# A change to a kernel

A Trainium2 kernel in raw Bass. Each change is traced through the code before it is run; then its result is given, and at the end why.

## The inputs

From the reference program:

~~~python
kernel_name = 'mk_gnn_preln_d2_gnn_r64_2a3422'
~~~

The reference program's inputs, by name, type and shape:

~~~text
x: float32 [100000, 128]
src: int32 [50000]
dst: int32 [50000]
edge_weight: float32 [50000]
L0_gnn_Ws: float32 [3, 128, 128]
L0_gnn_att_src: float32 [3, 128]
L0_gnn_att_dst: float32 [3, 128]
L0_gnn_bias: float32 [3, 128]
L1_gnn_We0: float32 [256, 128]
L1_gnn_be0: float32 [128]
L1_gnn_Wn0: float32 [256, 128]
L1_gnn_bn0: float32 [128]
L1_gnn_We1: float32 [384, 128]
L1_gnn_be1: float32 [128]
L1_gnn_Wn1: float32 [256, 128]
L1_gnn_bn1: float32 [128]
L1_gnn_We2: float32 [384, 128]
L1_gnn_be2: float32 [128]
L1_gnn_Wn2: float32 [256, 128]
L1_gnn_bn2: float32 [128]
~~~

## The kernel

This version passes the check below. Parts that the changes do not touch are left out, as marked.

~~~python
import numpy as np
import concourse.bass as bass
from concourse import mybir
from contextlib import ExitStack
N = 100000
E = 50000
C = 128
P = 128
U = 4
GE = -(-E // (P * U))
EP = GE * P * U
NB = GE * U * 2
# ... lines 13 to 30 left out
SG = 7
# ... lines 32 to 34 left out
ER, ED = 18, 14
assert W % MW == 0 and C % MW == 0 and WM * (N + 1) < 1 << 24 and MAPP * MAPN == N and TP * TU == TAIL and BP * BJ == NB and BP <= P and (NM - 1) * P * MU + LP * MU == N and LP <= P and GE % SG == 0 and all(sum(n) == GE and min(n) >= 4 for n in SIZES) and sum(NORM_SIZES) == GE
LAYERS = 3
# ... lines 38 to 44 left out
UE = 6
# ... lines 46 to 87 left out
def after(eng, sem, g, back=1):
    if g.i is not None or g.c >= back:
        eng.wait_ge(sem, g.count(1 - back))
def after_dma(eng, sem, g, each=16, since=0):
    if g.i is not None or g.c - since >= g.un:
        eng.wait_ge(sem, g.uses(0, each, since))
def after_dma_of(eng, sems, g, back, each=16, since=0):
    if g.i is not None or g.c - since >= back:
        old = g.before(back)
        eng.wait_ge(sems[old.slot], old.uses(1, each, since))
# ... lines 98 to 110 left out
def build(nc, x, edges, edge_w, dst_rows, src_lookups, bnd_rows, bnd_cols, bnd_numbers, slot_numbers, node_numbers,
# ... lines 112 to 115 left out
    V, S, T, Q = nc.vector, nc.scalar, nc.tensor, nc.gpsimd
# ... lines 117 to 132 left out
    dots = dram("dots", [2, EP])
# ... lines 134 to 139 left out
    with ExitStack() as ctx:
        def sb(name, shape, dt=f32, c=None):
            return (c or ctx).enter_context(nc.sbuf_tensor(name, shape, dt))
        settled = {}
        in_phase = []
        def sem(name):
            in_phase.append(nc.alloc_semaphore(name=name))
            return in_phase[-1]
# ... lines 148 to 152 left out
        def settle(eng):
            if eng.engine not in settled:
                settled[eng.engine] = nc.alloc_semaphore(name=f"settled_{len(settled)}")
            eng.sem_inc(settled[eng.engine], 1)
        def sems(name, n=4):
            return [sem(f"{name}{k}") for k in range(n)]
        banks = [ctx.enter_context(nc.psum_tensor(f"bank{k}", [P, U, P], f32)) for k in range(8)]
        flat_banks = [b[:, :, :].rearrange("p u e -> p (u e)") for b in banks]
# ... lines 161 to 164 left out
        ident = sb("ident", [P, P])
# ... lines 166 to 171 left out
        v_own = sb("v_own", [C, LAYERS, 2])
# ... lines 173 to 179 left out
        s_el = sem("edges_loaded")
# ... lines 181 to 186 left out
        with ExitStack() as c1:
# ... lines 188 to 204 left out
            before = sb("before", [GE, 1], f32, c1)
# ... lines 206 to 234 left out
            with nc.Block() as block:
# ... lines 236 to 354 left out
                def _(pe):
# ... lines 356 to 373 left out
                    T.transpose(banks[4][0:1, 1, 0:GE], all_kept[:, U * P - 1:U * P], ident[0:GE, 0:GE]).then_inc(s_tr, 1)
                    pe.wait_ge(s_dv, mark["opened"])
                    T.transpose(banks[5][0:GE, 0, 0:1], open_first[:, 0:GE], ident[0:1, 0:1]).then_inc(s_tr, 1)
# ... lines 377 to 396 left out
                def _(sp):
                    sp.dma_start(first_numbers[:, :], node_numbers).then_inc(s_nl, 16)
                    sp.dma_start(ident[:, :], eye).then_inc(s_ey, 16)
# ... lines 400 to 423 left out
        def norm_sems(name):
            return {k: sem(f"{name}_{k}") for k in ("stats", "moments", "var", "root", "rstd", "shift", "done")}
# ... lines 426 to 428 left out
        def norm_vector_a(v, z, t, rows, n, p, u):
            for k in range(u):
                last = V.bn_stats(t["st"][0:p, k, :], rows[0:p, k, :])
            last.then_inc(z["stats"], 1)
            v.wait_ge(z["stats"], n)
# ... lines 434 to 439 left out
        def norm_scalar_a(a, z, t, n, p, u):
            a.wait_ge(z["var"], n)
            S.activation(t["sc"][0:p, 1, 0:u], t["sc"][0:p, 0, 0:u], ACT.Sqrt).then_inc(z["root"], 1)
# ... lines 443 to 456 left out
        x_ld = sems("x_loaded", MR)
        norm_step, shifted, done1, done2 = (sem(k) for k in ("norm_step", "norm_shifted", "nodes_normed", "mid_nodes_normed"))
        h_st, g_st, r_st = sems("h_stored", 2), sems("h2_stored", 2), [sems(f"rows_stored{m}_", 2) for m in range(5)]
        d_t0, d_c0, c_t0, c_c0 = (sem(k) for k in ("d_transposed", "d_copied", "c_transposed", "c_copied"))
        d_mm, d_sg, d_ad, d_tr, d_rw = (sems(f"d_{k}", 3) for k in ("product", "gate", "added", "back", "rows"))
        c_mm, c_re, c_tr, c_rw = (sems(f"c_{k}", 3) for k in ("product", "relu", "back", "rows"))
        p_gx, p_rs = (sems(f"p_{k}", UX) for k in ("gathered", "rows_stored"))
        slots_set, p_mp = sem("node_slots_set"), sem("p_mapped")
        with ExitStack() as c2:
# ... lines 466 to 497 left out
            with nc.Block() as block:
                @block.sync
                def _(sp):
                    def load(g):
# ... lines 502 to 506 left out
                    def store(to, of, ready, landed, first=0):
                        def fn(g):
                            sp.wait_ge(ready, g.count())
# ... lines 510 to 561 left out
                def _(pe):
                    def enter(bank, of, ready, copied, made):
                        def fn(g):
                            p = parts(g)
                            pe.wait_ge(ready, g.count())
# ... lines 567 to 612 left out
                def _(a):
                    with nc.allow_non_contiguous_dma("slots of every node, beside its row"):
                        a.dma_start(tables[0][:, C:W], node_slots).then_inc(slots_set, 16)
                    def apply(k_, done, rows, to, landed, entered):
                        def fn(g):
                            p, t = parts(g), scales_of(g, k_)
                            a.wait_ge(shifted, g.c // MG + k_ * LN_LAG // MG + 1)
# ... lines 620 to 629 left out
                    def enter(bank, to, made, copied, used, back):
                        def fn(g):
# ... lines 632 to 634 left out
                            S.activation(to[g][:, :, 0:p], bank[:, :, 0:p], ACT.Copy).then_inc(copied, 1)
# ... lines 636 to 661 left out
                def _(v):
# ... lines 663 to 668 left out
                    def stats(k_, rows, loaded):
# ... lines 670 to 683 left out
                    def scales(g):
# ... lines 685 to 706 left out
                    def newton(g):
# ... lines 708 to 716 left out
                    def shifts(g):
# ... lines 718 to 720 left out
                        V.scalar_tensor_tensor(out=s[3], in0=s[3], scalar=-0.5, in1=s[2], op0=ALU.mult, op1=ALU.mult)\
                         .then_inc(shifted, 1)
# ... lines 723 to 730 left out
                    def stored(g, landed):
                        if g.i is not None or g.c >= 2:
                            v.wait_ge(landed[g.c % 2], g.value(g.c // 2 * 16, UN // 2 * 16))
                    def rows_of(m):
                        def fn(g):
                            p = parts(g)
                            v.wait_ge(d_tr[m], g.count())
                            if m < 2:
                                stored(g, r_st[m])
# ... lines 740 to 745 left out
                    def zrows_of(m):
                        def fn(g):
                            p = parts(g)
                            v.wait_ge(c_tr[m], g.count())
                            stored(g, r_st[2 + m])
# ... lines 751 to 756 left out
                    unrolled(v, GT, [(LAG_P[m] + 1, add(m)) for m in range(3)]
                             + [(1, newton), (0, stats(0, xm, x_ld))]
                             + [(LAG_B[0], rows_of(0)), (1, newton), (LAG_B[1], rows_of(1)), (LAG_B[2], rows_of(2))]
                             + [(16, stats(1, mid, None)), (LAG_ZB[0], zrows_of(0)), (1, newton), (LAG_ZB[1], zrows_of(1)),
                                (1, shifts), (LAG_ZB[2], zrows_of(2)), (0, scales)], UN, (scales, newton, shifts))
# ... lines 762 to 764 left out
        def flat(groups, work):
            work = [([g + lag for g in range(groups)] if isinstance(lag, int) else lag, fn) for lag, fn in work]
            for s in range(1 + max(steps[-1] for steps, _ in work)):
                for steps, fn in work:
                    for g in range(groups):
                        if steps[g] == s:
                            fn(g)
        def ready(eng, sem, n):
            if n > 0:
                eng.wait_ge(sem, n)
        def of_ring(name, n, shape=(P, U, P), dt=f32, c=None):
            return [sb(f"{name}{k}", list(shape), dt, c) for k in range(n)]
        def group_rows(t, g):
            return t[g * P * U:(g + 1) * P * U, :].rearrange("(p u) c -> p u c", p=P)
        def landed(eng, sem, g, each=16):
            eng.wait_ge(sem[g % len(sem)], (g // len(sem) + 1) * each)
        def left(eng, sem, g, each=16):
            if g >= len(sem):
                landed(eng, sem, g - len(sem), each)
        def all_landed(eng, sem, groups, each=16):
            for g in range(max(0, groups - len(sem)), groups):
                landed(eng, sem, g, each)
# ... lines 787 to 814 stand in the diff
                            n_norm[0] += 1
                            ins.then_inc(norm_step, 1)
                        def norm_seen():
                            v.wait_ge(norm_step, n_norm[0])
                        def tiles_of(g):
                            s = g // SG
                            return st[s % 2], [ms[s % 2][:, k, :] for k in range(4)]
                        def stats(g):
                            landed(v, ld, g)
                            for u in range(U):
                                norm(V.bn_stats(st[g // SG % 2][:, g % SG * U + u, :], rows[g % ER][:, u, :]))
                        def scales(g):
                            if g not in ends:
                                return
                            t, (a_, b_, y_, f_) = tiles_of(g)
                            ready(v, done, SG * (g // SG - 1))
# ... lines 831 to 844 left out
                        def newton(g):
                            if g not in ends:
# ... lines 847 to 852 left out
                            norm(V.scalar_tensor_tensor(out=y_, in0=a_, scalar=1.5, in1=y_, op0=ALU.add, op1=ALU.mult))
                            norm_seen()
                        def shifts(g):
                            if g not in ends:
                                return
# ... lines 858 to 868 stand in the diff
                            m, i = ms[g // SG % 2], g % SG * U
                            if g % SG == 0:
# ... lines 871 to 877 stand in the diff
                        def copy(g):
                            a.wait_ge(turned, g + 1)
                            ready(a, dotted, g - 1)
                            S.activation(hT[g % 2][:, :], flat_banks[g % 2], ACT.Copy).then_inc(copied, 1)
                        flat(GE, [(ED, apply), (ED + 1, copy)])
                    @block.tensor
# ... lines 884 to 899 stand in the diff
                            for u in range(U):
                                t = g * U + u
                                ready(q, done, t * (GE - 8) // (FIRST * U))
                                q.indirect_dma_start(
# ... lines 904 to 907 left out
        def gat_pass(l, rows_before, gathered_before):
# ... lines 909 to 913 left out
            ends = [b - 1 for b in begins[1:]]
# ... lines 915 to 923 left out
            scale_at = step_behind(lambda g: ends[block_of[g]] + 10)
            def later(n):
                return [s + n for s in scale_at]
            normal_at = step_behind(lambda g: scale_at[norm_ends[norm_of[g]]] + 9)
            XR, OR = FIRST if l == 0 else SB + 13, 9
            G0 = len(rows_before)
# ... lines 930 to 935 stand in the diff
                                                               ("raw_loaded", XQ)))
            sl, dl = sems(f"g{l}_scalars_loaded", 2), sems(f"g{l}_dots_stored", 2)
            decay_st = sems(f"g{l}_decays_stored", 3)
            pre_ld, pre_v, pre_p, pre_st, far_ld = (sem(f"g{l}_{k}") for k in (
# ... lines 940 to 945 stand in the diff
            rl, ns = sem(f"g{l}_last_marks_loaded"), sems(f"g{l}_norm_rows_stored", 3)
            norm_step, normed = sem(f"g{l}_norm_step"), sem(f"g{l}_normed")
            n_pre, n_seg, n_norm = [0], [0], [0]
            marks = {}
            with ExitStack() as c2:
                xs, xo = rows_before or of_ring(f"g{l}_xs", XR, c=c2), of_ring(f"g{l}_xo", OR, c=c2)
                gb = of_ring(f"g{l}_gb", 4, (P, U * P), c=c2)
                xw, acc = of_ring(f"g{l}_xw", 3, c=c2), of_ring(f"g{l}_acc", 3, (C, U * P), c=c2)
                so = of_ring(f"g{l}_so", 2, (P, UA, P), c=c2) if UA else None
                th, xn = of_ring(f"g{l}_th", 2, c=c2) if last_layer else None, of_ring(f"g{l}_xn", XN, c=c2)
                xh = None if last_layer else of_ring(f"g{l}_xh", 3, c=c2)
                xr = of_ring(f"g{l}_xr", XQ, c=c2) if last_layer else None
                half_ident = sb(f"g{l}_half_ident", [P, P], f32, c2) if last_layer else None
                if last_layer:
                    hn = of_ring(f"g{l}_hn", 3, c=c2)
                    marked = sb(f"g{l}_marked", [P, NT], f32, c2)
# ... lines 962 to 968 stand in the diff
                    return sizes[s] * U
                def tiles(s):
                    return slice(begins[s] * U, begins[s + 1] * U)
                zz = of_ring(f"g{l}_zz", 2, (P, ST), c=c2)
                sc, ee = of_ring(f"g{l}_sc", 2, (ST, 2, P), c=c2), of_ring(f"g{l}_ee", 2, (ST, 3, P), c=c2)
                ev, ex = of_ring(f"g{l}_ev", 2, (ST, 3, P), c=c2), of_ring(f"g{l}_ex", 2, (ST, 3, P), c=c2)
                mx, ls = of_ring(f"g{l}_mx", 2, (ST, P + 1), c=c2), of_ring(f"g{l}_ls", 2, (ST, P + 1), c=c2)
                t0, t1, pr, inv, gm = (of_ring(f"g{l}_{k}", 2, (ST, P), c=c2) for k in ("t0", "t1", "pr", "inv", "gm"))
                mc, lc = sb(f"g{l}_mc", [1, NT + 1], f32, c2), sb(f"g{l}_lc", [1, NT + 1], f32, c2)
                pc = of_ring(f"g{l}_pc", 2, (1, ST), c=c2)
                cols = of_ring(f"g{l}_cols", 3, (P, 2, ST), c=c2)
# ... lines 980 to 989 left out
                with nc.Block() as block:
                    @block.vector
                    def _(v):
# ... lines 993 to 1001 left out
                        if last_layer:
                            pre(V.tensor_scalar(half_ident[:, :], ident[:, :], 0.5, None, ALU.mult))
# ... lines 1004 to 1089 left out
                        def sum_carry(g):
                            if g not in ends:
# ... lines 1092 to 1100 left out
                        def shares(g):
                            if g not in ends:
# ... lines 1103 to 1122 left out
                        def columns(g):
                            if g not in ends:
# ... lines 1125 to 1127 left out
                            ready(v, scaled, begins[max(0, s - 2)])
                            ready(v, selfed, begins[max(0, s - 2)])
                            step(V.tensor_copy(cols[s % 3][:, :, 0:rows(s)], banks[7][:, 0:2, 0:rows(s)]))
                            marks["columns", s] = n_seg[0]
                        def source_dots(g):
                            landed(v, gx, g, 16 * U)
                            s = block_of[g]
                            ready(v, pb, 6 * (s - 2) + 1)
                            ready(v, sdot, g)
                            if l == 0:
                                V.tensor_copy(look[:, g * U:(g + 1) * U, :], xs[g % XR][:, :, C:C + MW]).then_inc(looked, 1)
                            for u in range(U):
                                i = (g - begins[s]) * U + u
                                last = V.tensor_tensor_reduce(out=junk[:, u, :], in0=xs[g % XR][:, u, 0:C], in1=v_src[:, l, :],
                                                              scale=1.0, scalar=0.0, op0=ALU.mult, op1=ALU.add,
                                                              accum_out=zz[s % 2][:, i:i + 1])
                            last.then_inc(sdot, 1)
# ... lines 1145 to 1155 stand in the diff
                        def sum_edges(g):
                            v.wait_ge(turned, g + 1)
                            landed(v, gl, g)
                            ready(v, product, g - 2)
                            ready(v, summed, g)
                            V.tensor_tensor_scan(acc[g % 3][:, :], gb[g % 4][:, :], flat_banks[g % 2],
                                                 acc[(g - 1) % 3][:, U * P - 1:U * P] if g else 0.0, ALU.mult, ALU.add)\
                             .then_inc(summed, 1)
                        def new_rows(g):
                            v.wait_ge(tanh, g + 1)
                            v.wait_ge(half, g + 1)
                            left(v, rl_, g)
                            ready(v, back, g - 3)
# ... lines 1169 to 1175 left out
                        def stats(g):
# ... lines 1177 to 1180 left out
                        def scales(g):
# ... lines 1182 to 1185 left out
                            t, (a_, b_, y_, f_) = st[s % 2][:, 0:n, :], (ms[s % 2][:, k, 0:n] for k in range(4))
                            mask = marked[:, norm_begins[s] * U:norm_begins[s + 1] * U]
                            v.wait_ge(rl, 16)
                            ready(v, normed, norm_begins[max(0, s - 1)])
# ... lines 1190 to 1214 left out
                        flat(GE, ([] if last_layer else [(later(6), new_rows)])
                             + [(6, logits), (7, arguments), (8, sum_carry), (9, columns), (5, source_dots), (later(1), add_self),
                                  (6, max_carry), (7, sums), (8, shares), (later(3), sum_edges)]
                             + ([(later(8), stats), (later(8), scales)] if last_layer else []))
                    @block.sync
                    def _(sp):
                        def load_own_scalars(g):
                            if g == 0:
                                for k in range(2):
                                    sp.dma_start(own_s[:, k, :], dots[k:k + 1, :].rearrange("a (g e) -> (a g) e", g=GE))\
# ... lines 1225 to 1235 left out
                        def load_scalars(g):
# ... lines 1237 to 1240 left out
                            ready(sp, ab, s - 1)
# ... lines 1242 to 1244 left out
                        def store_decays(g):
                            if g not in ends:
# ... lines 1247 to 1250 left out
                        def load_decays(g):
                            landed(sp, decay_st, block_of[g])
                            ready(sp, summed, g - 3)
                            sp.dma_start(gb[g % 4][:, :], decays[g * U:(g + 1) * U, :].rearrange("(a u) e -> a (u e)", a=1)
                                         .broadcast_to([P, U * P])).then_inc(gl[g % 4], 16)
                        def load_own(g):
                            ready(sp, new, g - OR + 1)
                            sp.dma_start(xo[g % OR][:, :, :], group_rows(own_of(l), g)).then_inc(ol[g % OR], 16)
                        def load_raw(g):
                            ready(sp, joined, g - XQ + 1)
                            sp.dma_start(xr[g % XQ][:, :, :], group_rows(raw_rows, g)).then_inc(xl[g % XQ], 16)
                        def store_rows(g):
# ... lines 1263 to 1265 left out
                              .then_inc(rl_[g % 4], 16)
                        def load_marks(g):
                            if g == 0:
                                sp.dma_start(marked[:, :], last_marks).then_inc(rl, 16)
                        def store_normed(g):
# ... lines 1271 to 1288 stand in the diff
                            if g < G0:
                                return
                            ready(q, scaled, g - XR + 1)
                            if l == 0:
                                ready(q, looked, g - XR + 1)
# ... lines 1294 to 1302 left out
                        flat(GE, [(0, gather)])
                    @block.tensor
                    def _(pe):
                        pe.wait_ge(pre_v, marks["scanned"])
                        T.transpose(banks[6][0:1, 0, 0:GE], own_d[:, 0:1], ident[0:GE, 0:GE])
                        T.transpose(banks[6][0:1, 1, 0:GE], kept_all[:, 0:1], ident[0:GE, 0:GE]).then_inc(pre_p, 1)
                        pe.wait_ge(pre_v, marks["row"])
                        T.transpose(banks[7][0:GE, 0, 0:1], pre_row[:, 2, 1:GE + 1], ident[0:1, 0:1]).then_inc(pre_p, 1)
                        pe.wait_ge(pre_v, marks["own"])
                        def dots_to_rows(g):
                            if g not in ends:
# ... lines 1314 to 1318 left out
                            T.transpose(banks[6][0:rows(s), 0, :], zz[s % 2][:, 0:rows(s)], ident[:, :]).then_inc(pb, 1)
                        def max_to_row(g):
                            if g not in ends:
# ... lines 1322 to 1325 left out
                            T.transpose(banks[6][0:1, 1, 0:n], mx[k][0:n, P:P + 1], ident[0:n, 0:n]).then_inc(pb, 1)
                        def max_to_column(g):
                            if g not in ends:
# ... lines 1329 to 1331 left out
                            T.transpose(banks[6][0:rows(s), 2, 0:1], mc[:, tiles(s)], ident[0:1, 0:1]).then_inc(pb, 1)
                        def sums_to_row(g):
                            if g not in ends:
# ... lines 1335 to 1338 left out
                            T.transpose(banks[6][0:1, 3, 0:n], ls[k][0:n, P:P + 1], ident[0:n, 0:n])
                            T.transpose(banks[6][0:1, 3, 64:64 + n], pr[k][0:n, P - 1:P], ident[0:n, 0:n]).then_inc(pb, 1)
                        def sums_to_column(g):
                            if g not in ends:
# ... lines 1343 to 1345 left out
                            T.transpose(banks[6][0:rows(s), 2, 64:65], lc[:, tiles(s)], ident[0:1, 0:1]).then_inc(pb, 1)
                        def to_columns(g):
                            if g not in ends:
# ... lines 1349 to 1354 left out
                            T.transpose(banks[7][:, 0, 0:n], ex[k][0:n, 1, :], ident[0:n, 0:n])
                            T.transpose(banks[7][:, 1, 0:n], ex[k][0:n, 2, :], ident[0:n, 0:n]).then_inc(pb, 1)
                        def turn(g):
                            pe.wait_ge(selfed, g + 1)
                            ready(pe, summed, g - 1)
                            for u in range(U):
                                last = T.transpose(banks[g % 2][:, u, :], xw[g % 3][:, u, :], ident[:, :])
                            last.then_inc(turned, 1)
                        def multiply(g):
                            to = banks[2 + g % 2]
                            pe.wait_ge(summed, g + 1)
                            if last_layer:
                                ready(pe, tanh, g - 1)
                            else:
                                ready(pe, new, g - 1)
# ... lines 1370 to 1375 left out
                        def join_rows(g):
# ... lines 1377 to 1379 left out
                            ready(pe, new, g - 1)
                            to = flat_banks[4 + g % 2]
                            T.matmul(to, lhsT=ident[:, :], rhs=xo[g % OR][:, :, :].rearrange("p u c -> p (u c)"),
                                     start=True, stop=False)
                            T.matmul(to, lhsT=ident[:, :], rhs=xr[g % XQ][:, :, :].rearrange("p u c -> p (u c)"),
# ... lines 1385 to 1387 left out
                        def turn_back(g):
                            pe.wait_ge(new, g + 1)
                            ready(pe, copied, g)
                            for u in range(U):
# ... lines 1392 to 1402 stand in the diff
                    def _(a):
                        def scale(g):
                            if g in begins:
                                a.wait_ge(vb, marks["columns", block_of[g]])
# ... lines 1407 to 1416 stand in the diff
                        def add_half(g):
                            landed(a, ol, g)
                            ready(a, new, g - 2)
                            S.activation(xh[g % 3][:, :, :], xo[g % OR][:, :, :], ACT.Copy, bias=0.5).then_inc(half, 1)
                        def join(g):
                            a.wait_ge(joined, g + 1)
                            ready(a, normed, g - XN + 1)
                            if g >= XN:
                                landed(a, rl_, g - XN)
                            S.activation(xn[g % XN][:, :, :], banks[4 + g % 2][:, :, :], ACT.Copy, bias=0.5).then_inc(new, 1)
                        def gate(g):
                            a.wait_ge(product, g + 1)
                            if last_layer:
                                ready(a, joined, g - 1)
                            S.activation(th[g % 2][:, :, :] if last_layer else banks[2 + g % 2][:, :, :],
                                         banks[2 + g % 2][:, :, :], ACT.Tanh, scale=0.5).then_inc(tanh, 1)
                        def weights(g):
                            if g not in ends:
# ... lines 1435 to 1440 left out
                            n = rows(s)
                            S.activation(ex[k][0:n, :, :], ev[k][0:n, :, :], ACT.Exp).then_inc(ab, 1)
                        def copy_back(g):
                            a.wait_ge(back, g + 1)
# ... lines 1445 to 1453 stand in the diff
                                a.wait_ge(norm_step, marks["scales", s])
                            left(a, ns, g)
                            for u in range(U):
                                i = (g - norm_begins[s]) * U + u
# ... lines 1458 to 1466 stand in the diff
            up = l == 1
            last_layer = l == LAYERS - 1
            slot_word = FIRSTS if up else LASTS
            ld, gx, ef, me = (sems(f"n{l}_{k}", UE) for k in ("loaded", "gathered", "feats_loaded", "mid_loaded"))
            nl_ = sems(f"n{l}_norms_loaded", UE)
            rw = sem(f"n{l}_out_rows_loaded")
            fs, rs, sc = (sems(f"n{l}_{k}", UE) for k in ("feats_stored", "rows_stored", "scattered"))
# ... lines 1474 to 1492 left out
            with ExitStack() as c2:
# ... lines 1494 to 1512 left out
                def flat_of(k, g):
                    return flat_banks[k + g.c % 2]
                def norm_of(g):
                    return flat_banks[4 + g.c % NR]
                def edges_of(g):
                    return flat_of(2, g) if last_layer else flat_banks[2 + g.c % 3]
                def messages_of(g):
                    return norm_of(g) if last_layer else edges_of(g)
                with nc.Block() as block:
                    @block.sync
                    def _(sp):
# ... lines 1524 to 1526 left out
                        def load(g):
# ... lines 1528 to 1533 left out
                            sp.dma_start(xd[g][:, :, :], slots_of(tables[L], g)).then_inc(ld[b], 16)
                            if last_layer:
                                sp.dma_start(n3[g][:, :], norm_rows[ds(group(g), 1), :, :].rearrange("a k e -> (a k) e"))\
                                  .then_inc(ld[b], 16)
                            sp.dma_start(km[g][:, :], keep_rows[:, ds(first_edge(g) + (0 if up else 1), P * U)]
                                         .broadcast_to([P, P * U])).then_inc(ld[b], 16)
                            if not last_layer:
                                sp.dma_start(m7[g][3:3 + U, :], not_owner[:, ds(first_edge(g) + (1 if up else 0), P * U)]
                                             .rearrange("a (u e) -> (a u) e", u=U)).then_inc(ld[b], 16)
# ... lines 1543 to 1561 left out
                        def store_rows(g):
# ... lines 1563 to 1597 left out
                    def _(pe):
                        def enter(g):
                            b = g.slot
                            pe.wait_ge(ld[b], g.uses(1, per_load))
# ... lines 1602 to 1623 left out
                        def weights(g):
# ... lines 1625 to 1665 left out
                    def _(a):
                        def copy_src(g):
                            a.wait_ge(src_t, g.count())
                            after(a, edge, g, 3)
                            S.activation(sT[g][:, :], flat_banks[0], ACT.Copy).then_inc(src_c, 1)
# ... lines 1671 to 1680 left out
                        def relu_rows(g):
                            after_dma_of(a, rs, g, 3)
                            a.wait_ge(node, g.count())
                            S.activation(xn[g][:, :, :], bank_of(6, g)[:, :, :], ACT.Relu).then_inc(rows, 1)
# ... lines 1685 to 1690 left out
                        def last_rows(g):
                            after_dma_of(a, sc, g, UE, 16 * U)
                            a.wait_ge(back, g.count())
                            S.activation(xn[g][:, :, :], banks[7][:, :, :], ACT.Copy).then_inc(rows, 1)
# ... lines 1695 to 1762 left out
    first, last = tiles[:, 0], tiles[:, -1]
    before = np.concatenate([np.full(1, -1, dst.dtype), last[:-1]])
# ... lines 1765 to 1809 left out
~~~

## The check

Each version is built for the chip and then run in the instruction-level simulator with its race detector on. The run must end, and the outputs must be finite and agree with the reference within bounds. A version can fail by a data race, a semaphore race, a deadlock, NaN or inf, wrong values, a read of memory that it has not written, or a refusal by the build. The simulator fills memory that was never written with NaN and refuses most reads of bytes that still belong to an earlier tile. The race detector takes semaphore waits and drains, with what follows from them, as order. Queue order serves between TensorE's matmuls and transposes, except in the row-tile case below; on another engine it does not order a compute instruction's write after an earlier compute instruction's read, whatever the distance. It also counts as data races, when nothing orders them, two engines on one PSUM bank and 32-partition quadrant, reads included; two matmuls from different row tiles of one tiling mode into one bank and quadrant; and two Pool instructions in which different Q7 cores both read or both write the same 16 partitions, the cores being counted from each operand's start partition. A wait on an engine's compute instruction covers its earlier compute instructions. Most reads of SBUF or PSUM bytes last written under another tensor's name are refused, padding included.

## Change 1, to the kernel above

~~~diff
--- before.py
+++ after.py
@@ -787,28 +787,38 @@
         def edges_pass(first_rows, first_gathered):
             ld, stored, ds_ = sems("edges_loaded", ER), sems("own_rows_stored", 8), sems("dots_stored", 4)
             norm_step, shifted, done = (sem(f"edges_norm_{k}") for k in ("step", "shifted", "done"))
-            turned, copied, dotted, out_ready = (sem(f"edges_{k}") for k in ("turned", "copied", "dotted", "dots_copied"))
+            turned, copied, dotted, cols_out, cols_turned, out_ready = (sem(f"edges_{k}") for k in (
+                "turned", "copied", "dotted", "dot_columns_copied", "dot_columns_turned", "dots_copied"))
+            affine, done_v = sem("edges_affine"), sem("edges_last_tile_done")
+            DB = 2 * SG * U
             ends, n_norm = [(s + 1) * SG - 1 for s in range(GE // SG)], [0]
             with ExitStack() as c2:
                 st, ms = of_ring("en_st", 2, (P, SG * U, 6), c=c2), of_ring("en_ms", 2, (P, 4, SG * U), c=c2)
                 rows, h = of_ring("en_rows", ER, c=c2), of_ring("en_h", 8, c=c2)
                 hT = of_ring("en_hT", 2, (C, U * P), c=c2)
-                dt = of_ring("en_dots", 4, (2, U * P), c=c2)
+                dc, dt = of_ring("en_dot_columns", 2, (P, DB), c=c2), of_ring("en_dots", 2, (DB, P), c=c2)
                 with nc.Block() as block:
                     @block.sync
                     def _(sp):
                         def load(g):
                             ready(sp, done, g - ER + 1)
+                            ready(sp, done_v, g - ER + 1)
                             sp.dma_start(rows[g % ER][:, :, :], group_rows(raw_rows, g)).then_inc(ld[g % ER], 16)
                         def store(g):
                             sp.wait_ge(done, g + 1)
+                            sp.wait_ge(done_v, g + 1)
                             sp.dma_start(group_rows(own0, g), h[g % 8][:, :, :]).then_inc(stored[g % 8], 16)
                         def store_dots(g):
-                            sp.wait_ge(out_ready, g + 1)
-                            sp.dma_start(dots[:, g * P * U:(g + 1) * P * U], dt[g % 4][:, :]).then_inc(ds_[g % 4], 16)
-                        flat(GE, [(0, load), (ED + 1, store), (ED + 5, store_dots)])
+                            if g not in ends:
+                                return
+                            b = g // SG
+                            sp.wait_ge(out_ready, b + 1)
+                            for k in range(2):
+                                sp.dma_start(dots[k, b * SG * U * P:(b + 1) * SG * U * P].rearrange("(t e) -> t e", e=P),
+                                             dt[b % 2][k * SG * U:(k + 1) * SG * U, :]).then_inc(ds_[b % 2], 16)
+                        flat(GE, [(0, load), (ED + 1, store), (ED + 6, store_dots)])
                         all_landed(sp, stored, GE)
-                        all_landed(sp, ds_, GE)
+                        all_landed(sp, ds_, GE // SG, 32)
                     @block.vector
                     def _(v):
                         def norm(ins):
@@ -858,11 +868,33 @@
                             _, (a_, b_, y_, f_) = tiles_of(g)
                             V.scalar_tensor_tensor(out=f_, in0=f_, scalar=-0.5, in1=y_, op0=ALU.mult, op1=ALU.mult)\
                              .then_inc(shifted, 1)
+                        def last_tile(g):
+                            m, i = ms[g // SG % 2], g % SG * U + U - 1
+                            v.wait_ge(shifted, g // SG + 1)
+                            left(v, stored, g)
+                            ready(v, turned, g - 7)
+                            V.tensor_scalar(h[g % 8][:, U - 1, :], rows[g % ER][:, U - 1, :], m[:, 2, i:i + 1],
+                                            m[:, 3, i:i + 1], ALU.mult, ALU.add).then_inc(affine, 1)
+                        def last_relu(g):
+                            v.wait_ge(affine, g + 1)
+                            V.tensor_scalar(h[g % 8][:, U - 1, :], h[g % 8][:, U - 1, :], 0.0, None, ALU.max).then_inc(done_v, 1)
+                        def copy_columns(g):
+                            if g not in ends:
+                                return
+                            b = g // SG
+                            v.wait_ge(dotted, g + 1)
+                            ready(v, cols_turned, b - 1)
+                            V.tensor_copy(dc[b % 2][:, :].rearrange("p (k t) -> p k t", k=2),
+                                          flat_banks[2 + b % 2][:, 0:DB].rearrange("p (t k) -> p k t", k=2)).then_inc(cols_out, 1)
                         def copy_dots(g):
-                            v.wait_ge(dotted, g + 1)
-                            left(v, ds_, g)
-                            V.tensor_copy(dt[g % 4][:, :], flat_banks[2 + g % 4][0:2, :]).then_inc(out_ready, 1)
-                        flat(GE, [(4, newton), (5, newton), (6, newton), (6, shifts), (ED + 4, copy_dots), (3, stats), (3, scales)])
+                            if g not in ends:
+                                return
+                            b = g // SG
+                            v.wait_ge(cols_turned, b + 1)
+                            left(v, ds_, b, 32)
+                            V.tensor_copy(dt[b % 2][:, :], flat_banks[4 + b % 2][0:DB, 0:P]).then_inc(out_ready, 1)
+                        flat(GE, [(ED, last_tile), (4, newton), (5, newton), (6, newton), (6, shifts), (ED + 4, copy_columns),
+                                  (ED + 5, copy_dots), (ED, last_relu), (3, stats), (3, scales)])
                     @block.scalar
                     def _(a):
                         def apply(g):
@@ -871,7 +903,7 @@
                                 a.wait_ge(shifted, g // SG + 1)
                             left(a, stored, g)
                             ready(a, turned, g - 7)
-                            for u in range(U):
+                            for u in range(U - 1):
                                 last = S.activation(h[g % 8][:, u, :], rows[g % ER][:, u, :], ACT.Relu,
                                                     bias=m[:, 3, i + u:i + u + 1], scale=m[:, 2, i + u:i + u + 1])
                             last.then_inc(done, 1)
@@ -884,16 +916,27 @@
                     def _(pe):
                         def turn(g):
                             pe.wait_ge(done, g + 1)
+                            pe.wait_ge(done_v, g + 1)
                             ready(pe, copied, g - 1)
                             for u in range(U):
                                 last = T.transpose(banks[g % 2][:, u, :], h[g % 8][:, u, :], ident[:, :])
                             last.then_inc(turned, 1)
                         def dot(g):
+                            b, i = g // SG, g % SG * U
                             pe.wait_ge(copied, g + 1)
-                            ready(pe, out_ready, g - 3)
-                            T.matmul(flat_banks[2 + g % 4][0:2, :], lhsT=v_own[:, 0, :], rhs=hT[g % 2][:, :],
-                                     start=True, stop=True).then_inc(dotted, 1)
-                        flat(GE, [(ED, turn), (ED + 2, dot)])
+                            ready(pe, cols_out, b - 1)
+                            for u in range(U):
+                                last = T.matmul(flat_banks[2 + b % 2][:, 2 * (i + u):2 * (i + u) + 2],
+                                                lhsT=hT[g % 2][:, u * P:(u + 1) * P], rhs=v_own[:, 0, :], start=True, stop=True)
+                            last.then_inc(dotted, 1)
+                        def turn_dots(g):
+                            if g not in ends:
+                                return
+                            b = g // SG
+                            pe.wait_ge(cols_out, b + 1)
+                            ready(pe, out_ready, b - 1)
+                            T.transpose(flat_banks[4 + b % 2][0:DB, 0:P], dc[b % 2][:, :], ident[:, :]).then_inc(cols_turned, 1)
+                        flat(GE, [(ED, turn), (ED + 2, dot), (ED + 5, turn_dots)])
                     @block.gpsimd
                     def _(q):
                         for g in range(FIRST):
@@ -930,6 +973,9 @@
             XN = SG + 5 if last_layer else 4
             XQ = 6
             UA = 0 if l == 1 else 2
+            UA_END = GE - 18
+            def by_scalar(g):
+                return UA if g < UA_END else 0
             gx = gathered_before or sems(f"g{l}_gathered", XR)
             looked = sem(f"g{l}_lookups_kept")
             ol, gl, rl_, xl = (sems(f"g{l}_{k}", n) for k, n in (("own_loaded", OR), ("decay_loaded", 4), ("rows_stored", 4),
@@ -940,6 +986,8 @@
                 "own_scalars_loaded", "own_scalar_step", "own_scalars_turned", "own_scalars_stored",
                 "tile_fars_loaded"))
             vb, pb, ab = (sem(f"g{l}_{k}") for k in ("softmax_step", "softmax_turned", "softmax_weights"))
+            cols_out, cols_turned = sem(f"g{l}_dot_columns_copied"), sem(f"g{l}_dot_columns_turned")
+            DG, DB = SG, 2 * SG * U
             sdot, scaled, selfed, turned, summed, product, tanh, half, new, joined, back, copied, dotted, dots_out = (
                 sem(f"g{l}_{k}") for k in ("source_dots", "scaled", "self_added", "turned", "summed", "product", "tanh", "half",
                                            "new_rows", "rows_joined", "turned_back", "copied", "dotted", "dots_copied"))
@@ -962,7 +1010,8 @@
                     st = of_ring(f"g{l}_st", 2, (P, SG * U, 6), c=c2)
                     ms = of_ring(f"g{l}_ms", 2, (P, 4, SG * U), c=c2)
                 nT = None if last_layer else of_ring(f"g{l}_nT", 2, (C, U * P), c=c2)
-                dt = None if last_layer else of_ring(f"g{l}_dt", 2, (2, U * P), c=c2)
+                dc = None if last_layer else sb(f"g{l}_dot_columns", [P, DB], f32, c2)
+                dt = None if last_layer else of_ring(f"g{l}_dt", 2, (DB, P), c=c2)
                 junk = sb(f"g{l}_junk", [P, U, P], f32, c2)
                 ST = SB * U
                 def rows(s):
@@ -1145,11 +1194,11 @@
                         def add_self(g):
                             v.wait_ge(scaled, g + 1)
                             landed(v, ol, g)
-                            for u in range(U - UA):
+                            for u in range(U - by_scalar(g)):
                                 last = V.scalar_tensor_tensor(out=xw[g % 3][:, u, :], in0=xo[g % OR][:, u, :],
                                                               scalar=column(g, 1, u), in1=xw[g % 3][:, u, :],
                                                               op0=ALU.mult, op1=ALU.add)
-                            if UA:
+                            if by_scalar(g):
                                 last = V.tensor_tensor(xw[g % 3][:, U - UA:U, :], xw[g % 3][:, U - UA:U, :], so[g % 2][:, :, :],
                                                        ALU.add)
                             last.then_inc(selfed, 1)
@@ -1271,18 +1320,23 @@
                             sp.wait_ge(normed, g + 1)
                             sp.dma_start(group_rows(tables[LAYERS], g), hn[g % 3][:, :, :]).then_inc(ns[g % 3], 16)
                         def store_dots(g):
-                            sp.wait_ge(dots_out, g + 1)
-                            sp.dma_start(dots[:, g * P * U:(g + 1) * P * U], dt[g % 2][:, :]).then_inc(dl[g % 2], 16)
+                            if g % DG < DG - 1:
+                                return
+                            b = g // DG
+                            sp.wait_ge(dots_out, b + 1)
+                            for k in range(2):
+                                sp.dma_start(dots[k, b * DG * U * P:(b + 1) * DG * U * P].rearrange("(t e) -> t e", e=P),
+                                             dt[b % 2][k * DG * U:(k + 1) * DG * U, :]).then_inc(dl[b % 2], 16)
                         flat(GE, [(0, load_own_scalars), (6, store_own_scalars), (7, load_scalars),
                                   (9, store_decays), (later(1), load_decays), (later(-2), load_own)]
                              + ([(later(1), load_raw), (later(4), load_marks), (later(8), store_rows),
                                  ([n + 1 for n in normal_at], store_normed)] if last_layer
-                                else [(later(7), store_rows), (later(9), store_dots)]))
+                                else [(later(7), store_rows), (later(10), store_dots)]))
                         all_landed(sp, rl_, GE)
                         if last_layer:
                             all_landed(sp, ns, GE)
                         else:
-                            all_landed(sp, dl, GE)
+                            all_landed(sp, dl, GE // DG, 32)
                     @block.gpsimd
                     def _(q):
                         def gather(g):
@@ -1392,11 +1446,19 @@
                                 last = T.transpose(banks[4][:, u, :], xn[g % XN][:, u, :], ident[:, :])
                             last.then_inc(back, 1)
                         def dot(g):
+                            i = g % DG * U
                             pe.wait_ge(copied, g + 1)
-                            ready(pe, dots_out, g)
-                            T.matmul(flat_banks[5][0:2, :], lhsT=v_own[:, l + 1, :], rhs=nT[g % 2][:, :],
-                                     start=True, stop=True).then_inc(dotted, 1)
-                        flat(GE, [(6, max_to_row), (8, sums_to_column), (later(2), turn), (later(4), multiply)]
+                            ready(pe, dots_out, g // DG)
+                            for u in range(U):
+                                last = T.matmul(flat_banks[5][:, 2 * (i + u):2 * (i + u) + 2], lhsT=nT[g % 2][:, u * P:(u + 1) * P],
+                                                rhs=v_own[:, l + 1, :], start=True, stop=True)
+                            last.then_inc(dotted, 1)
+                        def turn_dots(g):
+                            if g % DG < DG - 1:
+                                return
+                            pe.wait_ge(cols_out, g // DG + 1)
+                            T.transpose(flat_banks[5][0:DB, P:2 * P], dc[:, :], ident[:, :]).then_inc(cols_turned, 1)
+                        flat(GE, ([] if last_layer else [(later(9), turn_dots)]) + [(6, max_to_row), (8, sums_to_column), (later(2), turn), (later(4), multiply)]
                              + [(5, dots_to_rows), (6, max_to_column), (7, sums_to_row), (8, to_columns)]
                              + ([(later(6), join_rows)] if last_layer else [(later(7), turn_back), (later(8), dot)]))
                     @block.scalar
@@ -1407,10 +1469,10 @@
                             ready(a, turned, g - 2)
                             for u in range(U):
                                 last = S.activation(xw[g % 3][:, u, :], xs[g % XR][:, u, 0:C], ACT.Copy, scale=column(g, 0, u))
-                            if UA:
+                            if by_scalar(g):
                                 landed(a, ol, g)
                                 ready(a, selfed, g - 1)
-                            for u in range(U - UA, U):
+                            for u in range(U - by_scalar(g), U):
                                 last = S.activation(so[g % 2][:, u - U + UA, :], xo[g % OR][:, u, :], ACT.Copy,
                                                     scale=column(g, 1, u))
                             last.then_inc(scaled, 1)
@@ -1445,9 +1507,18 @@
                             ready(a, dotted, g - 1)
                             S.activation(nT[g % 2][:, :], flat_banks[4], ACT.Copy).then_inc(copied, 1)
                         def copy_dots(g):
+                            if g % DG < DG - 1:
+                                return
+                            b = g // DG
+                            a.wait_ge(cols_turned, b + 1)
+                            left(a, dl, b, 32)
+                            S.activation(dt[b % 2][:, :], flat_banks[5][0:DB, P:2 * P], ACT.Copy).then_inc(dots_out, 1)
+                        def copy_columns(g):
+                            if g % DG < DG - 1:
+                                return
                             a.wait_ge(dotted, g + 1)
-                            left(a, dl, g)
-                            S.activation(dt[g % 2][:, :], flat_banks[5][0:2, :], ACT.Copy).then_inc(dots_out, 1)
+                            S.activation(dc[:, :].rearrange("p (k t) -> p k t", k=2),
+                                         flat_banks[5][:, 0:DB].rearrange("p (t k) -> p k t", k=2), ACT.Copy).then_inc(cols_out, 1)
                         def normalise(g):
                             s = norm_of[g]
                             if g in norm_begins:
@@ -1458,9 +1529,9 @@
                                 last = S.activation(hn[g % 3][:, u, :], xn[g % XN][:, u, :], ACT.Relu,
                                                     bias=ms[s % 2][:, 3, i:i + 1], scale=ms[s % 2][:, 2, i:i + 1])
                             last.then_inc(normed, 1)
-                        flat(GE, [(7, weights), (scale_at, scale)] + ([(later(7), join)] if last_layer else [(later(4), add_half)])
+                        flat(GE, [(7, weights), (scale_at, scale)] + ([] if last_layer else [(later(9), copy_dots)]) + ([(later(7), join)] if last_layer else [(later(4), add_half)])
                              + [(later(5), gate)]
-                             + ([(normal_at, normalise)] if last_layer else [(later(7), copy_back), (later(8), copy_dots)]))
+                             + ([(normal_at, normalise)] if last_layer else [(later(7), copy_back), (later(8), copy_columns)]))
             end_phase()
         def net_pass(l):
             L = LAYERS + l
~~~

### Trace

1. Hunks in order.
- `edges_pass` setup: semaphores `cols_out`, `cols_turned`, `affine`, `done_v`; `DB = 2 * SG * U`; rings `dc` (P, DB) x2 and `dt` (DB, P) x2 instead of four (2, 512).
- Sync: `load`, `store` also wait on `done_v`; `store_dots` once per block of 7, at lag ED+6; final drain `all_landed(sp, ds_, GE // SG, 32)`.
- Vector: `last_tile`, `last_relu` on `h[g % 8][:, U - 1, :]`; `copy_columns` from banks 2/3 to `dc`; `copy_dots` from banks 4/5 to `dt`; new order in `flat`.
- Scalar: `apply` covers tiles 0..2 only.
- Tensor: `turn` also waits on `done_v`; `dot` makes four matmuls into columns of bank 2 + b%2; `turn_dots` into bank 4 + b%2 at ED+5.
- `gat_pass`: `UA_END`, `by_scalar`; `cols_out`, `cols_turned`, `DG`, `DB`; single `dc`, `dt` (DB, P) x2; `add_self` and `scale` use `by_scalar(g)`; dot storing, turning and copying per block in bank 5; lists in `flat` changed.

2. Constants. P·U = 512, GE = ceil(50000/512) = 98, SG = 7, so 14 blocks, ends 6, 13, ..., 97. DB = 56. `dots` has 98·512 = 50176 columns, and block 13 ends at 14·28·128 = 50176. In bounds. Ring `dt` shrinks from four 2048-byte buffers to two of 512 bytes, `dc` adds two of 224 bytes: no space question.

3. `last_tile` operands. Who wrote `m[:, 2, i]` and `m[:, 3, i]`? `shifts` for block s runs at step 7s+6+6 = 7s+12, and `v.wait_ge(shifted, g // SG + 1)` covers f_ and, as a wait on an instruction that followed `norm_seen()`, y_. For g = 0, step 14 comes after step 12. `rows[g % ER]` was waited for by `landed(v, ld, g)` in `stats(g)` at step g+3. Closed.

4. Can `h[g % 8]` be overwritten early? For g = 8: `left(v, stored, 8)` needs store 0, and `ready(v, turned, 1)` needs `turn(0)`. Both readers are covered. `last_relu` runs in place after `v.wait_ge(affine, g + 1)`, so the same-engine read-after-write the Trainium skill's VectorE page warns about has its semaphore. Apply writes tiles 0..2, the Vector engine tile 3; disjoint. Closed.

5. Can `rows` or `ms` be overwritten while `last_tile` reads? Load 18 waits for `done_v` at 1, which follows affine 1. `scales` of block 2 (end 20, step 23) rewrites `ms[0]`; `last_tile(6)` ran at step 20 and its affine was waited for by `last_relu(6)` at step 20. Closed.

6. New matmuls: `lhsT=hT[...]` is [128, 128], `rhs=v_own[:, 0, :]` is [128, 2], output [128, 2] fp32 at columns 2(i+u), up to 54:56. Each has `start=True`; per the Trainium skill's PSUM page this clears bits across the bank, not data, and no column accumulates further, so earlier columns survive. `copy_columns` reads all 56 columns after `dotted` ≥ g+1. The transpose takes `dc` [128, 56] to [56, 128]; row order k·28+t matches `store_dots`. Values are right. Is the bank held alone? Block b+1 goes to the other bank, and block b+2 waits on `ready(pe, cols_out, b + 1)`. Closed.

7. Is the order of the four queues compatible with these waits? `flat` emits, for every step s, the work items in list order. Vector list: `last_tile` (14), newtons and shifts, `copy_columns` (18), `copy_dots` (19), `last_relu` (14), `stats`, `scales`. PE list: `turn` (14), `dot` (16), `turn_dots` (19).
Take the first end, g = 6, whose `copy_columns` is at step 24. It waits dotted ≥ 7. `dot(6)` is at PE step 22 and needs copied 7, hence turned 7, hence done_v 7 from `last_relu(6)` at Vector step 20. That has been issued. On the PE, the turns up to step 22 reach `turn(8)`, needing done_v 9, from `last_relu(8)` at Vector step 22. Also earlier. So step 24's `copy_columns(6)` completes, and cols_out becomes 1. Step 24 then issues `last_relu(10)`, leaving done_v at 11.

8. Step 25, Vector: `last_tile(11)` runs first. Its waits are shifted ≥ 2, stored for group 3 and turned ≥ 4, all met. Neither `newton` nor `shifts` depends on the PE. Then `copy_dots(6)`:
`v.wait_ge(cols_turned, b + 1)` with b = 0, so cols_turned ≥ 1. `last_relu(11)` comes after it in the same step, because (ED, last_relu) stands behind (ED + 5, copy_dots).

9. Step 25, PE: `turn(11)` comes first, since 11+14 = 25: `pe.wait_ge(done_v, g + 1)` asks for 12. Next `dot(9)`, then `turn_dots(6)`, 6+19 = 25, which holds the only `.then_inc(cols_turned, 1)` of this pass. Can `turn_dots(6)` be reached earlier? Waits and instructions are emitted in program order on the PE stream; the skill's reorder window only pulls weight loads ahead, while matmuls stay in order. So it stands behind the wait for done_v 12.

10. Does anything else raise `done_v`? The only `.then_inc(done_v, 1)` is in `last_relu`, one per group. The twelfth is `last_relu(11)`, which is behind `copy_dots(6)` on the Vector queue. Cycle:
- Vector `copy_dots(6)` waits for PE `turn_dots(6)`;
- `turn_dots(6)` stands behind `turn(11)`;
- `turn(11)` waits for done_v 12 from `last_relu(11)`;
- `last_relu(11)` stands behind `copy_dots(6)`.
Is there slack in a threshold? `wait_ge` is direct, not `ready` with an offset, and 11 < 12. No timing avoids it.

11. Is the index of `flat` read rightly? `work` becomes lists `[g + lag ...]`; the outer loop is s, the next loop walks `work`, the inner loop picks the g with steps[g] == s. Same step, list order decides. Confirmed for both queues.

12. Remaining places. The old order had `copy_dots` depend only on `dotted`, with nothing on the PE waiting for a Vector item later in the same step; the new `done_v` wait in `turn` creates the backward edge. In `gat_pass`, `turn_dots` at later(9) is first in the PE list and `copy_dots` at later(9) stands early in the scalar list, ahead of the next group's later(8) items. `dot` of the next block waits `ready(pe, dots_out, g // DG)`, covering the reader of bank 5. The single `dc` is rewritten only after `copy_dots` saw cols_turned. `step_behind` is left out, so its exact steps are not checked.

13. `by_scalar`: for g ≥ 80 it is 0, both `scale` and `add_self` switch on the same g, `so` is neither written nor read, and the four-tile loop covers all tiles. `last` is always set. For l = 1, UA = 0 and nothing alters. Closed.

14. Does a race come before step 25? Steps 3 to 6 found every new access ordered, and banks 4/5 in this pass are touched only by `turn_dots` and `copy_dots`, joined by `cols_turned`. The certain fault is the cycle of steps 8 to 10, met in the first block's end. Forecast: the run stops with the Vector engine waiting for cols_turned ≥ 1 and the PE for done_v ≥ 12.

Verdict before the run: it deadlocks (chance of passing: 2 in 100).

### Result

The version deadlocked.

~~~text
DeadlockException: Deadlock detected!
simulate(): machine quiescent with 11 timeline(s) still parked — deadlock:
  Core 0: DVE waits for PE, PE waits for DVE.
  The program has branches, so an instruction said to be still to come may never run.
  Core 0: DVE is stuck at I-40478 (TensorCopy, kernel.py:895): edges_dot_columns_turned (Sem170) is 0 and must be >= 1. PE I-42749 (Matmult, kernel.py:938) would add 1, but comes 9 instructions after I-42738, where PE is stuck; 13 more instructions would add to it.
  Core 0: PE is stuck at I-42738 (EventSemaphore, just before kernel.py:922): edges_last_tile_done (Sem173) is 11 and must be >= 12. DVE I-40480 (TensorScalarPtr, kernel.py:880) would add 1, but comes 1 instruction after I-40478, where DVE is stuck; 86 more instructions would add to it.
  Core 0: PL is stuck at I-43996 (RegisterMove, just before kernel.py:946): edges_norm_done (Sem165) is 13 and must be >= 14. ACT I-41923 (Activation, kernel.py:907) would add 1, but comes 5 i
~~~

## Trying a fix

Step 10 found this cycle: DVE at I-40478 is `copy_dots(6)` with Sem170 at 0 of 1, and PE at I-42738 is `turn(11)` with Sem173 at 11 of 12. `last_relu` has to precede `copy_dots` within a step; the tile split and the batching stay.

~~~diff
--- before.py
+++ after.py
@@ -895,5 +895,5 @@
                             V.tensor_copy(dt[b % 2][:, :], flat_banks[4 + b % 2][0:DB, 0:P]).then_inc(out_ready, 1)
                         flat(GE, [(ED, last_tile), (4, newton), (5, newton), (6, newton), (6, shifts), (ED + 4, copy_columns),
-                                  (ED + 5, copy_dots), (ED, last_relu), (3, stats), (3, scales)])
+                                  (ED, last_relu), (ED + 5, copy_dots), (3, stats), (3, scales)])
                     @block.scalar
                     def _(a):
~~~

At step 25 `last_relu(11)` now raises `edges_last_tile_done` to 12 before `copy_dots(6)` waits, so `turn(11)` and then `turn_dots(6)` can issue. `copy_columns` still precedes `last_relu`, but needs a dot from PE two steps back and, from block 2 on, a `turn_dots` thirteen steps back. No count, buffer or wait changes. The risk is a second fault in `gat_pass`, where `step_behind` and several readers are left out; its printed order looks sound. Chance of passing: 88 in 100.

The patched version failed with a semaphore race.

~~~text
SemaphoreRace: DVE (I-40944) waits for semaphore $158 dots_stored0 >= 32, which can be met by SP (I-39692) (incremented it to 16), SP (I-39693) (incremented it to 32) and also by SP (I-39782) (incremented it to 48), SP (I-39783) (incremented it to 64): on hardware the wait may pass after either.
~~~

### A second try, on top of the first

The first fault is gone: no deadlock is reported, and an older slip that it hid now shows. `ds_` is still `sems("dots_stored", 4)`, but `store_dots` raises `ds_[b % 2]`. `left(v, ds_, b, 32)` goes by `len(sem)`, 4, so it first waits at b = 4, for `dots_stored0` >= 32. SP I-39692 and I-39693 (block 0) meet that, yet I-39782 and I-39783 (block 2) raise the same semaphore before that wait, unordered with block 0's landings. `dt` has two buffers, yet `left` has no wait on `ds_` for their reuse at b = 2 and 3, and `all_landed` would wait on `dots_stored2` and `dots_stored3`, which nothing raises. The ring gets two semaphores; indexing by `b % 4` would leave `left` waiting for the store four blocks back, where `dt` has two buffers. In `gat_pass`, `dl` already has two.

~~~diff
--- before.py
+++ after.py
@@ -786,5 +786,5 @@
                 landed(eng, sem, g, each)
         def edges_pass(first_rows, first_gathered):
-            ld, stored, ds_ = sems("edges_loaded", ER), sems("own_rows_stored", 8), sems("dots_stored", 4)
+            ld, stored, ds_ = sems("edges_loaded", ER), sems("own_rows_stored", 8), sems("dots_stored", 2)
             norm_step, shifted, done = (sem(f"edges_norm_{k}") for k in ("step", "shifted", "done"))
             turned, copied, dotted, cols_out, cols_turned, out_ready = (sem(f"edges_{k}") for k in (
~~~

`copy_dots` at b = 2 now waits for `dots_stored0` >= 32. Block 2's stores need `out_ready` 3, which follows that wait, so their increments are ordered. The stores of block 0 stand at step 26 and this wait at step 39, so no cycle arises. The final drain asks 7 * 32 = 224 of each semaphore, exactly what seven blocks give. The remaining risk is a fault in `gat_pass`, which neither run is known to have reached. Chance of passing: 88 in 100.

The patched version passed the check.

The run confirms the one-line order change and the two-semaphore ring together. The order change was run alone and ended in the semaphore race; the two-semaphore ring was not run alone. The patched version was not run on a chip. Both cure their faults and keep the tile split and the batching. `turn_dots` listed before `turn` on TensorE would, by the code, break the first cycle as well. The first forecast looked for a second fault in `gat_pass`; it lay in `edges_pass`.

## Why change 1 failed

From the code and the first message, a wait blocks all that follows it on its engine's stream, so list order within a step counts. Before the change, `turn` had no wait on the Vector engine's tile work and `copy_dots` needed no later TensorE item. A chip would hang too: streams and thresholds are the program itself.

The second rule comes from `left`, which takes both its distance and its index from `len(sem)`. Before the change `dt` had four buffers, indexed `g % 4` like its four semaphores. Among equal DMA increments of one semaphore, one that a wait did not count must be ordered after that wait or after the counted increments. No wait of `left` on `ds_` stands between block 0's store of `dt[0]` and block 2's copy into it. On a chip too, `left` at b = 6 waits for `ds_[2]` at 32, which no line raises.

The trace in hindsight. The forecast was right, by the right cause. Steps 7 to 10 decided it.

Step 14 is false: "Steps 3 to 6 found every new access ordered". None checks the reuse of `dt` against `ds_`. The first cycle hid that fault, and the run with only the order mended showed it as a semaphore race. The hang at b = 6 that the same length brings was not reached by a reported message; it follows from the code. The patched version, with `sems("dots_stored", 2)`, has neither.

Step 12 also says that the old `copy_dots` depended "only on `dotted`"; it waited for `left(v, ds_, g)` as well, which does not touch the cycle. `step_behind` in step 12 rested on left-out lines.

To carry over. When a change adds a two-way handoff between engines to step-ordered work lists, follow both engines' streams in order across the steps; within one step the list order decides. When a ring and its semaphore index shrink, check that the semaphore list shrinks as well, since `left` and `all_landed` count by its length.
